# A change to a kernel

A Trainium2 kernel in Tile for eight cores. Each change is traced through the code before it is run; then its result is given, and at the end why.

## The inputs

From the reference program:

~~~python
kernel_name = 'mk_adj_ffn_d1_adj_r2_ceec9e'
~~~

The reference program's inputs, by name, type and shape, before any split over the cores:

~~~text
x: bfloat16 [8192, 128]
adj: bfloat16 [8192, 8192]
L0_gnn_W: bfloat16 [128, 128]
L0_gnn_B: bfloat16 [128]
L0_ffn_gate_w: bfloat16 [128, 16]
L0_ffn_gate_b: bfloat16 [16]
L0_ffn_w1: bfloat16 [16, 128, 256]
L0_ffn_b1: bfloat16 [16, 256]
L0_ffn_w2: bfloat16 [16, 256, 128]
L0_ffn_b2: bfloat16 [16, 128]
L0_ffn_gamma: bfloat16 [128]
L0_ffn_beta: bfloat16 [128]
~~~

## The kernel

This version passes the check below.

~~~python
import heapq
import math
import random
from contextlib import ExitStack
import numpy as np
from concourse import mybir
BF = mybir.dt.bfloat16
F16 = mybir.dt.float16
F32 = mybir.dt.float32
I16 = mybir.dt.int16
U16 = mybir.dt.uint16
U32 = mybir.dt.uint32
A = mybir.AluOpType
AF = mybir.ActivationFunctionType
N = 8192
D = 128
E = 16
F = 256
ROWS = [384, 384, 128, 128]
BASE = [sum(ROWS[:b]) for b in range(len(ROWS))]
NB = len(ROWS)
CJ = {384: 8, 128: 16}
SUB = 1
EPS = 1e-5
S = 4096.0
KREC = 32500.0
SQ2 = math.sqrt(2.0)
TUNE = dict(
    pre=6,
    rsq=[[2], [7], [9, 10], [12], [15, 16, 17, 18]],
    lead=[130, 50, -30, 140, 190],
    pc=[-330, -430, -150, 180],
    pl=[94, -152, -112, 334],
    fold=-280,
    bias=1.0,
    seed=32159,
    amp=0,
    v=3,
    r=8,
    x0=3,
    w=6,
    vp=[0, 15, 11, 21, 13, 14, 6, 18, 17, 20],
    vd=[12, 1, 5, 7, 9, 22],
    tp=[11, 12, 13, 14, 20, 18, 10, 17, 5, 3, 2, 16, 9, 7],
    xd=[11, 14, 8, 13, 0, 7, 23, 18, 17, 16],
)
class Plan:
    LAG = 0.16
    def __init__(self, slots):
        self.ops, self.free, self.rng = {}, dict(slots), random.Random(TUNE["seed"])
    def add(self, name, engines, deps, prio, emit, take=(), give=(), table=None, after=0.0, batch=None):
        assert name not in self.ops, name
        self.ops[name] = dict(name=name, engines=dict(engines), deps=list(deps), prio=prio, emit=emit, take=list(take),
                              give=list(give), table=table, after=after, batch=batch, key=(prio + TUNE["amp"] * self.rng.random(), len(self.ops)))
    def run(self):
        order, free, table, now = [], dict(self.free), None, 0.0
        warm, run_start, run_end = False, 0.0, -9.0
        unmet = {n: len(set(o["deps"])) for n, o in self.ops.items()}
        users = {n: [] for n in self.ops}
        idle, ready, left = {}, {}, {}
        events = [(0.0, 0, "go", None)]
        count = 1
        def post(t, kind, what):
            nonlocal count
            heapq.heappush(events, (t, count, kind, what))
            count += 1
        for n, o in self.ops.items():
            for d in set(o["deps"]):
                users[d].append(n)
            for e in o["engines"]:
                idle.setdefault(e, 0.0)
                ready.setdefault(e, {})
            if o["batch"] is not None:
                left.setdefault(o["batch"], set()).add(n)
            if not unmet[n]:
                post(o["after"], "ready", n)
        current = None
        todo = len(self.ops)
        while todo:
            assert events, ("stuck", now, [n for e in ready for n in ready[e]][:20], free)
            now = events[0][0]
            while events and events[0][0] <= now:
                _, _, kind, what = heapq.heappop(events)
                if kind == "ready":
                    for e in self.ops[what]["engines"]:
                        ready[e][what] = self.ops[what]
                elif kind == "slot":
                    free[what] += 1
            started = True
            while started:
                started = False
                for e in idle:
                    if idle[e] > now or not ready[e]:
                        continue
                    for o in sorted(ready[e].values(), key=lambda o: o["key"]):
                        if any(free[t] < o["take"].count(t) for t in o["take"]):
                            continue
                        dur, other = o["engines"][e], None
                        if len(o["engines"]) > 1:
                            for f, alt in o["engines"].items():
                                if f != e:
                                    queue = sum(p["engines"][f] for p in ready[f].values() if p["key"] < o["key"])
                                    if max(idle[f], now) + TUNE["bias"] * queue + alt < now + dur:
                                        other = f
                        if other is not None:
                            continue
                        if o["batch"] is not None and current != o["batch"]:
                            group = left[o["batch"]]
                            if current is not None or any(n not in ready[e] for n in group) or free["w"] < len(group):
                                continue
                        if o["table"] == 17 and current is not None:
                            continue
                        break
                    else:
                        continue
                    if o["batch"] is not None:
                        left[o["batch"]].discard(o["name"])
                        current = o["batch"] if left[o["batch"]] else None
                    if o["table"] is not None:
                        dur += 1.3 * (o["table"] != table)
                        table = o["table"]
                    if e == "PE":
                        gap = now - run_end
                        if gap > 3.4:
                            warm = False
                        if gap > 0.8:
                            run_start = now
                        warm = warm or now - run_start > 4.6
                        dur *= 1.0 if warm else 1.65
                        run_end = now + dur
                    end = now + dur
                    idle[e] = end
                    order.append((now, o, e))
                    todo -= 1
                    for f in o["engines"]:
                        del ready[f][o["name"]]
                    for t in o["take"]:
                        free[t] -= 1
                    post(end, "go", None)
                    for t in o["give"]:
                        post(end + self.LAG, "slot", t)
                    for n in users[o["name"]]:
                        unmet[n] -= 1
                        if not unmet[n]:
                            post(max(end + self.LAG, self.ops[n]["after"]), "ready", n)
                    started = True
        return order
def input_shard_spec():
    every = ("core_a", "core_b", "hbm")
    return {"adj": (every, None), "x": (every, None)}
def kernel(tc, ins, outs):
    nc = tc.nc
    out = outs[0]
    adj, x = ins["adj"], ins["x"]
    cmat_np = (np.eye(D) - 1.0 / D).astype(np.float32)
    dmat_np = np.eye(D, dtype=np.float32)
    dmat_np[D - 1, :] = -1.0
    dmat_np[D - 1, D - 1] = 0.0
    e127_np = np.zeros((1, D), np.float32)
    e127_np[0, D - 1] = 1.0
    sel_np = np.zeros((E, E, D), np.float32)
    for e in range(E):
        sel_np[e, e, :] = 1.0
    iota_np = np.broadcast_to(np.arange(E, dtype=np.uint32), (D, E)).copy()
    cmat_d = nc.inline_tensor(cmat_np, name="cmat_d")
    dmat_d = nc.inline_tensor(dmat_np, name="dmat_d")
    e127_d = nc.inline_tensor(e127_np, name="e127_d")
    sel_d = nc.inline_tensor(sel_np.reshape(E, E * D), name="sel_d")
    iota_d = nc.inline_tensor(iota_np, name="iota_d")
    ident_d = nc.inline_tensor(np.eye(D, dtype=np.float32), name="ident_d")
    gt_d = [nc.dram_tensor(f"gt_d{b}", [E, ROWS[b]], F16) for b in range(NB)]
    with ExitStack() as ctx:
        cp = ctx.enter_context(tc.sbuf_pool(name="consts", bufs=1))
        rp = ctx.enter_context(tc.sbuf_pool(name="rp", bufs=TUNE["r"]))
        ep = ctx.enter_context(tc.sbuf_pool(name="ep", bufs=TUNE["x0"]))
        wp = ctx.enter_context(tc.sbuf_pool(name="wp", bufs=TUNE["w"]))
        fp = ctx.enter_context(tc.sbuf_pool(name="fp", bufs=2))
        hp_ = ctx.enter_context(tc.sbuf_pool(name="hp_", bufs=3))
        sp = ctx.enter_context(tc.sbuf_pool(name="sp", bufs=3))
        pag = ctx.enter_context(tc.psum_pool(name="pag", bufs=1))
        pst = ctx.enter_context(tc.psum_pool(name="pst", bufs=2))
        ph = ctx.enter_context(tc.psum_pool(name="ph", bufs=4))
        po = ctx.enter_context(tc.psum_pool(name="po", bufs=1))
        def cj(b):
            return CJ[ROWS[b]]
        def load_chunk(b, c):
            r = rp.tile([128, cj(b), ROWS[b]], BF, name="r")
            w = cj(b) * 128
            nc.sync.dma_start_transpose(
                out=r[:], in_=adj[BASE[b]:BASE[b] + ROWS[b], c * w:(c + 1) * w])
            return r
        lctx = ExitStack()
        lnp = lctx.enter_context(tc.sbuf_pool(name="lnp", bufs=1))
        rtiles = {}
        w1 = lnp.tile([D, E, F], BF, name="w1")
        w2 = cp.tile([128, E, 2, D], BF, name="w2")
        xown = cp.tile([128, 8, D], BF, name="xown")
        xn = lnp.tile([128, 8, D], BF, name="xn")
        ymine = lnp.tile([128, 8, D], F16, name="ymine")
        y = cp.tile([128, 8, 8, D], F16, name="y")
        epsb = cp.tile([128, 1], F32, name="epsb")
        nc.vector.memset(epsb[:], EPS)
        warmup = cp.tile([128, 1], F32, name="warmup")
        nc.vector.memset(warmup[:], 1.0)
        cmat = cp.tile([D, D], BF, name="cmat")
        nc.gpsimd.dma_start(out=cmat[:], in_=cmat_d[:, :])
        dmat = cp.tile([D, D], BF, name="dmat")
        nc.gpsimd.dma_start(out=dmat[:], in_=dmat_d[:, :])
        e127 = cp.tile([1, D], BF, name="e127")
        nc.gpsimd.dma_start(out=e127[:], in_=e127_d[:, :])
        W = cp.tile([D, D], BF, name="W")
        nc.scalar.dma_start(out=W[:], in_=ins["L0_gnn_W"][:, :])
        gw = cp.tile([D, E], BF, name="gw")
        nc.scalar.dma_start(out=gw[:], in_=ins["L0_ffn_gate_w"][:, :])
        brow = cp.tile([1, D], BF, name="brow")
        nc.scalar.dma_start(out=brow[:], in_=ins["L0_gnn_B"][:].unsqueeze(0))
        gbb = cp.tile([128, E], F32, name="gbb")
        nc.gpsimd.dma_start(out=gbb[:], in_=ins["L0_ffn_gate_b"][:].partition_broadcast(128))
        iota = cp.tile([D, E], U32, name="iota")
        nc.scalar.dma_start(out=iota[:], in_=iota_d[:, :])
        ident = cp.tile([D, D], F32, name="ident")
        nc.scalar.dma_start(out=ident[:], in_=ident_d[:, :])
        b1 = cp.tile([D, F], F16, name="b1")
        nc.vector.memset(b1[:], 0.0)
        nc.gpsimd.dma_start(out=b1[0:E], in_=ins["L0_ffn_b1"][:, :])
        sel = cp.tile([D, E, D], F16, name="sel")
        nc.vector.memset(sel[:], 0.0)
        nc.gpsimd.dma_start(out=sel[0:E], in_=sel_d[:, :].rearrange("k (e m) -> k e m", e=E))
        b2 = cp.tile([D, D], F16, name="b2")
        nc.vector.memset(b2[:], 0.0)
        G = cp.tile([D, max(ROWS) // 128, D], F32, name="G")
        nc.vector.memset(G[:], 0.0)
        nc.gpsimd.dma_start(out=b2[0:E], in_=ins["L0_ffn_b2"][:, :])
        gam = cp.tile([128, D], F32, name="gam")
        nc.gpsimd.dma_start(out=gam[:], in_=ins["L0_ffn_gamma"][:].partition_broadcast(128))
        bet = cp.tile([128, D], F32, name="bet")
        nc.gpsimd.dma_start(out=bet[:], in_=ins["L0_ffn_beta"][:].partition_broadcast(128))
        def const(shape, v, dt, name):
            t = cp.tile(shape, dt, name=name)
            nc.gpsimd.memset(t[:], v)
            return t
        tiny = const([128, 1], 1e-6 / S, F32, "tiny")
        mhalf = const([128, 4], -0.5, F32, "mhalf")
        ee = const([128, 4], math.e, F32, "ee")
        zero = const([128, 1], 0.0, F32, "zero")
        offb = const([128, 1], SQ2 * 8.0 / S, F32, "offb")
        gbp = None
        env = {}
        plan = Plan(dict(r=TUNE["r"], x0=TUNE["x0"], w=TUNE["w"], agg=1, st=2, h=4, o=1, xg=2, hs=3, xrs=1, fin=1, ln=1))
        DVE, ACT, POOL, PE, SP = "DVE", "ACT", "POOL", "PE", "SP"
        VE = {DVE: nc.vector, POOL: nc.gpsimd}
        def tt2(n):
            return n / 1920 + 0.08
        def ts4(n):
            return n / 3840 + 0.08
        def p1(n):
            return n / 960 + 0.07
        def act(n):
            return n / 1200 + 0.1
        def pool(n):
            return n / 1150 + 0.1
        def mm(n, k=1):
            return k * n / 2000
        chunks = [(b, c) for b in range(NB) for c in range(64 // cj(b))]
        index = {k: i for i, k in enumerate(chunks)}
        rsq_of = {chunks[i]: (n, group[0]) for n, group in enumerate(TUNE["rsq"]) for i in group}
        def add_chunk(b, c):
            k, g = (b, c), 10 * index[(b, c)]
            shape = [128, cj(b), ROWS[b]]
            n = cj(b) * ROWS[b]
            def ld(e):
                env["r", k] = load_chunk(b, c)
            plan.add(("r", k), {SP: n / 1142 + 0.28}, plan_after(["recv2"], index[k]), g - 200, ld, take=["r"], after=1.5)
            rd = rdy[k] = plan_delay(("r", k), 2.0)
            if k in rsq_of:
                def rsq(e):
                    env["w", k] = wp.tile(shape, F16, name="w")
                    nc.scalar.activation(out=env["w", k][:], in_=env["r", k][:], func=AF.Abs_reciprocal_sqrt, scale=1.0 / S, bias=tiny[:])
                def uu(e):
                    nc.vector.tensor_tensor(out=env["r", k][:].bitcast(I16), in0=env["w", k][:], in1=env["w", k][:], op=A.mult)
                batch, first = rsq_of[k]
                plan.add(("rsq", k), {ACT: act(n) + 0.09}, [rd], 10 * first - TUNE["lead"][batch] + index[k] * 0.01, rsq, take=["w"], table=15, batch=batch)
                plan.add(("u", k), {DVE: tt2(n)}, [("rsq", k)], g + 1, uu)
                off, bias = S + 8.0, offb
            else:
                def x0(e):
                    env["x0", k] = ep.tile(shape, BF, name="x0")
                    VE[e].tensor_scalar(out=env["x0", k][:].bitcast(U16), in0=env["r", k][:].bitcast(U16), scalar1=-1.0, scalar2=KREC, op0=A.mult, op1=A.add)
                def t1(e):
                    nc.vector.tensor_tensor(out=env["r", k][:].bitcast(F16), in0=env["r", k][:], in1=env["x0", k][:], op=A.mult)
                def t2(e):
                    t = env["r", k][:].bitcast(F16)
                    VE[e].tensor_scalar(out=t, in0=t, scalar1=-S, scalar2=2.0017 * S, op0=A.mult, op1=A.add)
                def t3(e):
                    r = env["r", k][:]
                    nc.vector.tensor_tensor(out=r.bitcast(I16), in0=env["x0", k][:], in1=r.bitcast(F16), op=A.mult)
                plan.add(("x0", k), {DVE: ts4(n)} if index[k] in TUNE["xd"] else {POOL: pool(n)}, [rd], g, x0, take=["x0"])
                plan.add(("t1", k), {DVE: tt2(n)}, [("x0", k)], g + 1, t1)
                plan.add(("t2", k), {POOL: pool(n)} if index[k] in TUNE["tp"] else {DVE: ts4(n)}, [("t1", k)], g + 1, t2)
                plan.add(("u", k), {DVE: tt2(n)}, [("t2", k)], g + 1, t3, give=["x0"])
                off, bias = S, zero
            def v(e):
                u = env["r", k][:].bitcast(I16)
                VE[e].tensor_scalar(out=u, in0=u, scalar1=1.0, scalar2=-off, op0=A.mult, op1=A.add)
            def derf(e):
                if k not in rsq_of:
                    env["w", k] = wp.tile(shape, F16, name="w")
                nc.scalar.activation(out=env["w", k][:], in_=env["r", k][:].bitcast(U16), func=AF.Derivative_Erf, scale=SQ2 / S, bias=bias[:])
            def mms(e):
                if c == 0:
                    env["agg", b] = pag.tile([128, ROWS[b]], F32, name="agg")
                if k == chunks[-1]:
                    nc.gpsimd.tensor_copy(out=mine1[:, W1COLS:W1COLS + 1], in_=env["w", k][:, 0, 0:1])
                for i in range(cj(b)):
                    jt = c * cj(b) + i
                    nc.tensor.matmul(out=env["agg", b][:], lhsT=y[:, jt // 8, jt % 8, :], rhs=env["w", k][:, i, :], start=(jt == 0), stop=(jt == 63))
            either = {DVE: ts4(n), POOL: pool(n)}
            if index[k] in TUNE["vp"] + TUNE["vd"]:
                del either[DVE if index[k] in TUNE["vp"] else POOL]
            plan.add(("v", k), either, [("u", k)], g + 1 + TUNE["v"], v)
            plan.add(("derf", k), {ACT: act(n) + 0.09}, [("v", k)], g + 2, derf, take=[] if k in rsq_of else ["w"], give=["r"], table=17)
            prev = [("mm", chunks[index[k] - 1])] if c else []
            plan.add(("mm", k), {PE: mm(ROWS[b], cj(b)) + 0.05}, [("derf", k)] + prev + ["recv"], g + 3, mms,
                     take=["agg"] if c == 0 else [], give=["w"])
        def plan_delay(name, d):
            plan.add(("lag", name), {("lag", name): d}, [name], 0, lambda e: None)
            return ("lag", name)
        def plan_after(names, k):
            return [] if k < TUNE["pre"] else names
        def add_ln1():
            st8 = cp.tile([128, 8, 6], F32, name="st8")
            mv8 = cp.tile([128, 8, 2], F32, name="mv8")
            rs8 = cp.tile([128, 8], F32, name="rs8")
            nm8 = cp.tile([128, 8], F32, name="nm8")
            def ldxn(e):
                nc.sync.dma_start(out=xn[:], in_=x[:, :].rearrange("(t p) d -> p t d", p=128))
            def bn(e):
                for t in range(8):
                    nc.vector.bn_stats(out=st8[:, t, :], in_=xn[:, t, :])
                for t in range(8):
                    nc.vector.bn_aggr(out=mv8[:, t, :], in_=st8[:, t, :])
            def rstd(e):
                nc.gpsimd.memset(ymine[:, :, D - 1:], 1.0)
                nc.scalar.activation(out=rs8[:], in_=mv8[:, :, 1], func=AF.Abs_reciprocal_sqrt, bias=epsb[:])
            def ln(e):
                nc.vector.scalar_tensor_tensor(out=nm8[:], in0=mv8[:, :, 0], scalar=-1.0, in1=rs8[:], op0=A.mult, op1=A.mult)
                for t in range(8):
                    nc.vector.tensor_scalar(out=ymine[:, t, :D - 1], in0=xn[:, t, :D - 1], scalar1=rs8[:, t:t + 1], scalar2=nm8[:, t:t + 1], op0=A.mult, op1=A.add)
            def send(e):
                gather(y, ymine, "R p t d -> S p R t d")
            plan.add("xn", {SP: 1.46}, [], -2000, ldxn, after=1.5)
            plan.add("bn", {DVE: 2.3}, [plan_delay("xn", 2.0)], -900, bn)
            plan.add("rstd", {ACT: 0.2}, ["bn"], -900, rstd, table=15)
            plan.add("ln", {DVE: 1.2}, ["rstd"], -900, ln)
            plan.add("consts", {SP: 1.1}, [("r", chunks[0])], -1500, lambda e: None)
            plan.add("send", {POOL: 0.5}, ["ln"] + [rdy[k] for k in chunks[:TUNE["pre"]]], -900, send)
            plan.add("recv", {("none", "y"): 6.5}, ["send"], 0, lambda e: None)
            plan.add("recv2", {("none", "y"): 1.1}, ["recv"], 0, lambda e: None)
        def add_fold():
            def ldw1(e):
                nc.sync.dma_start(out=w1[:], in_=ins["L0_ffn_w1"][:, :, :].rearrange("e d f -> d e f"))
            def ldxo(e):
                for b in range(NB):
                    ns = ROWS[b] // 128
                    nc.sync.dma_start(
                        out=xown[:, BASE[b] // 128:BASE[b] // 128 + ns, :],
                        in_=x[BASE[b]:BASE[b] + ROWS[b], :].rearrange("(p s) d -> p s d", s=ns))
            def ldw2(e):
                nc.sync.dma_start(out=w2[:], in_=ins["L0_ffn_w2"][:, :, :].rearrange("e (f g) h -> f e g h", g=2))
            plan.add("w1", {SP: 3.2}, [("r", chunks[6])], -200, ldw1)
            plan.add("xo", {SP: 1.2}, ["w1"], -200, ldxo)
            plan.add("w2", {SP: 3.2}, [("r", chunks[7])], -200, ldw2)
            w1d, xod, w2d = plan_delay("w1", 2.0), plan_delay("xo", 2.0), plan_delay("w2", 2.0)
            env["Wc"] = cp.tile([D, D], F32, name="Wc")
            env["gwc"] = cp.tile([D, E], F32, name="gwc")
            env["w1c"] = cp.tile([D, E, 2, 128], F16, name="w1c")
            def wps(e):
                env["wps"] = po.tile([D, D], F32, name="wps", tag="o")
                nc.tensor.matmul(out=env["wps"][:], lhsT=dmat[:], rhs=W[:], start=True, stop=False)
                nc.tensor.matmul(out=env["wps"][:], lhsT=e127[:], rhs=brow[:], start=False, stop=True)
            def wev(e):
                nc.scalar.activation(out=env["Wc"][:], in_=env["wps"][:], func=AF.Copy, scale=math.sqrt(math.pi) / 2)
            def gps(e):
                env["gps"] = po.tile([D, E], F32, name="gps", tag="o")
                nc.tensor.matmul(out=env["gps"][:], lhsT=cmat[:], rhs=gw[:], start=True, stop=True)
            def gev(e):
                nc.vector.tensor_copy(out=env["gwc"][:], in_=env["gps"][:])
            plan.add("wps", {PE: 0.3}, [], 0, wps, take=["o"], after=9.0)
            plan.add("wev", {ACT: 0.2}, ["wps"], 0, wev, give=["o"])
            plan.add("gps", {PE: 0.3}, ["wev"], 0, gps, take=["o"])
            plan.add("gev", {DVE: 0.1}, ["gps"], 0, gev, give=["o"])
            def b1s(e):
                nc.gpsimd.tensor_scalar(out=b1[:], in0=b1[:], scalar1=1.0 / D, scalar2=0.0, op0=A.mult, op1=A.add)
            plan.add("b1s", {POOL: 0.4}, [], 0, b1s, after=6.0)
            def p1f(k):
                def f(e):
                    env["p1", k] = ph.tile([D, 2, F], F32, name="p1", tag="h")
                    for j in range(2):
                        nc.tensor.matmul(out=env["p1", k][:, j, :], lhsT=cmat[:], rhs=w1[:, 2 * k + j, :], start=True, stop=False)
                        nc.tensor.matmul(out=env["p1", k][:, j, :], lhsT=sel[:, 2 * k + j, :], rhs=b1[:], start=False, stop=True)
                return f
            def p1e(k):
                def f(e):
                    o, i = env["w1c"][:, 2 * k:2 * k + 2, :, :], env["p1", k][:].rearrange("d e (p g) -> d e g p", g=2)
                    if e == ACT:
                        nc.scalar.activation(out=o, in_=i, func=AF.Copy)
                    else:
                        nc.vector.tensor_copy(out=o, in_=i)
                return f
            for k in range(E // 2):
                plan.add(("p1", k), {PE: 0.6}, [w1d, "b1s"], TUNE["fold"] + k, p1f(k), take=["h"])
                plan.add(("p1e", k), {ACT: 0.48, DVE: 0.61}, [("p1", k)], TUNE["fold"] + k, p1e(k), give=["h"])
            def fold_end(e):
                nonlocal gbp
                lctx.close()
                gbp = ctx.enter_context(tc.sbuf_pool(name="gbp", bufs=1))
            plan.add("folded", {"none": 0.01}, [("p1e", k) for k in range(E // 2)], 0, fold_end)
            return xod, w2d
        W1COLS = BASE[NB - 1]
        mine1 = cp.tile([128, W1COLS + 2], BF, name="mine1")
        mine2 = cp.tile([128, 1024 - W1COLS], BF, name="mine2")
        nc.gpsimd.memset(mine1[:, W1COLS + 1:], 0.0)
        def add_ffn(b, xod, w2d):
            last = b == NB - 1
            R = ROWS[b]
            ns = R // 128
            s0 = BASE[b] // 128
            p0 = 10 * (index[(b, 0)] + 64 // cj(b))
            pc = p0 + TUNE["pc"][b]
            pl = p0 + TUNE["pl"][b]
            T = {}
            def al(key, shape, dt, bufs=None, pool=sp):
                T[key] = pool.tile(shape, dt, name=key) if bufs is None else pool.tile(shape, dt, name=key, bufs=bufs)
                return T[key]
            def st(name, engines, deps, emit, pr=0.0, take=(), give=()):
                plan.add((name, b), engines, [d if not (isinstance(d, str) and (d, b) in plan.ops) else (d, b) for d in deps], pr, emit, take=take, give=give)
            def f_aggs(e):
                o = al("aggs", [128, R], F32, bufs=1)
                if e == ACT:
                    nc.scalar.activation(out=o[:], in_=env["agg", b][:], func=AF.Copy)
                else:
                    nc.vector.tensor_copy(out=o[:], in_=env["agg", b][:])
            st("aggs", {ACT: act(R), DVE: p1(R)}, [("mm", chunks[index[(b, 0)] + 64 // cj(b) - 1])], f_aggs, pc, give=["agg"])
            def f_x1p(e):
                T["x1p"] = pst.tile([128, ns, D], F32, name="x1p", tag="st")
                for s in range(ns):
                    nc.tensor.matmul(out=T["x1p"][:, s, :], lhsT=T["aggs"][:, s::ns], rhs=env["Wc"][:], start=True, stop=True)
            st("x1p", {PE: 0.3 * ns}, ["aggs", "wev"], f_x1p, pc, take=["st"])
            def f_x1(e):
                al("x1", [128, ns, D], F32)
                nc.vector.tensor_tensor(out=T["x1"][:], in0=T["x1p"][:], in1=xown[:, s0:s0 + ns, :], op=A.add)
            st("x1", {DVE: p1(R)}, ["x1p", xod], f_x1, pc, give=["st"])
            def f_xr(e):
                T["xr"] = pst.tile([128, ns, 128], F32, name="xr", tag="st")
                for s in range(ns):
                    nc.tensor.transpose(out=T["xr"][:, s, :], in_=T["x1"][:, s, :], identity=ident[:])
            st("xr", {PE: 0.25 * ns}, ["x1"], f_xr, pc, take=["st"])
            def f_xrs(e):
                al("xrs", [128, ns, 128], F32, bufs=1)
                if e == ACT:
                    nc.scalar.activation(out=T["xrs"][:], in_=T["xr"][:], func=AF.Copy)
                else:
                    nc.vector.tensor_copy(out=T["xrs"][:], in_=T["xr"][:])
            st("xrs", {ACT: act(R), DVE: p1(R)}, ["xr"], f_xrs, pc, take=["xrs"], give=["st"])
            def f_lg(e):
                T["lg"] = pst.tile([128, ns, E], F32, name="lg", tag="st")
                for s in range(ns):
                    nc.tensor.matmul(out=T["lg"][:, s, :], lhsT=T["xrs"][:, s, :], rhs=env["gwc"][:], start=True, stop=True)
            st("lg", {PE: 0.35 * ns}, ["xrs", "gev"], f_lg, pc, take=["st"], give=["xrs"])
            def stats_ops(src, tag, shift, deps, pr):
                def f_bn(e):
                    a = al(tag + "st", [128, ns, 6], F32)
                    m = al(tag + "mv", [128, ns, 2], F32)
                    for s in range(ns):
                        nc.vector.bn_stats(out=a[:, s, :], in_=T[src][:, s, :])
                    for s in range(ns):
                        nc.vector.bn_aggr(out=m[:, s, :], in_=a[:, s, :])
                    rs = al(tag + "rs", [128, ns], F32)
                    nc.vector.tensor_scalar(out=rs[:], in0=m[:, :, 1], scalar1=EPS, scalar2=None, op0=A.add)
                def f_pow(e):
                    nc.gpsimd.tensor_tensor(out=T[tag + "rs"][:], in0=T[tag + "rs"][:], in1=mhalf[:, 0:ns], op=A.pow)
                def f_nm(e):
                    nm = al(tag + "nm", [128, ns], F32)
                    VE[e].tensor_tensor(out=nm[:], in0=T[tag + "mv"][:, :, 0], in1=T[tag + "rs"][:], op=A.mult)
                    VE[e].tensor_scalar(out=nm[:], in0=nm[:], scalar1=-1.0, scalar2=shift, op0=A.mult, op1=A.add)
                st(tag + "bn", {DVE: 0.28 * ns + 0.3}, deps, f_bn, pr)
                st(tag + "pow", {POOL: 0.3 + 0.2 * ns}, [tag + "bn"], f_pow, pr)
                st(tag + "nm", {DVE: 0.3, POOL: 0.35}, [tag + "pow"], f_nm, pr)
            stats_ops("x1", "a", 1.0, ["x1"], pc)
            def f_h2(s):
                def f(e):
                    if s == 0:
                        al("h2", [128, ns, D], F32)
                    VE[e].tensor_scalar(out=T["h2"][:, s, :], in0=T["x1"][:, s, :], scalar1=T["ars"][:, s:s + 1], scalar2=T["anm"][:, s:s + 1], op0=A.mult, op1=A.add)
                return f
            for s in range(ns):
                st("h2%d" % s, {DVE: 0.26, POOL: 0.43}, ["anm"] + (["h20"] if s else []), f_h2(s), pc + 1)
            def f_top(e):
                lgs = al("lgs", [128, ns, E], F32)
                m8 = al("m8", [128, ns, 8], F32)
                for s in range(ns):
                    nc.vector.scalar_tensor_tensor(out=lgs[:, s, :], in0=T["lg"][:, s, :], scalar=T["ars"][:, s:s + 1], in1=gbb[:], op0=A.mult, op1=A.add)
                for s in range(ns):
                    nc.vector.max(out=m8[:, s, :], in_=lgs[:, s, :])
                pe = al("pe", [128, ns], F32)
                nc.vector.tensor_tensor(out=pe[:], in0=m8[:, :, 1], in1=m8[:, :, 0], op=A.subtract)
            def f_idx(e):
                i8 = al("i8", [128, ns, 8], U32)
                for s in range(ns):
                    nc.vector.max_index(out=i8[:, s, :], in_max=T["m8"][:, s, :], in_values=T["lgs"][:, s, :])
                oh = al("oh", [128, ns, 2, E], F32)
                nc.vector.tensor_tensor(out=oh[:], in0=iota[:].unsqueeze(1).unsqueeze(1).to_broadcast([128, ns, 2, E]),
                                        in1=i8[:, :, 0:2].unsqueeze(3).to_broadcast([128, ns, 2, E]), op=A.is_equal)
            def f_pp(e):
                nc.gpsimd.tensor_tensor(out=T["pe"][:], in0=ee[:, 0:ns], in1=T["pe"][:], op=A.pow)
            def f_G(e):
                for s in range(ns):
                    nc.vector.scalar_tensor_tensor(out=G[:, s, 0:E], in0=T["oh"][:, s, 1, :], scalar=T["pe"][:, s:s + 1], in1=T["oh"][:, s, 0, :], op0=A.mult, op1=A.add)
            def f_gT(e):
                T["gT"] = pst.tile([128, ns, 128], F32, name="gT", tag="st")
                for s in range(ns):
                    nc.tensor.transpose(out=T["gT"][:, s, :], in_=G[:, s, :], identity=ident[:])
            def f_GT(e):
                GT = al("GT", [128, R], F16)
                i = T["gT"][:].rearrange("e s q -> e (s q)")
                if e == ACT:
                    nc.scalar.activation(out=GT[:], in_=i, func=AF.Copy)
                else:
                    nc.vector.tensor_copy(out=GT[:], in_=i)
            def f_inv(e):
                inv = al("inv", [128, ns], F32)
                nc.vector.tensor_scalar(out=inv[:], in0=T["pe"][:], scalar1=1.0, scalar2=None, op0=A.add)
                nc.vector.reciprocal(out=inv[:], in_=inv[:])
            st("top", {DVE: 0.22 * ns + 0.2}, ["lg", "apow"], f_top, pc, give=["st"])
            st("pp", {POOL: 0.3 + 0.2 * ns}, ["top"], f_pp, pc)
            st("idx", {DVE: 0.1 * ns + 0.3}, ["top"], f_idx, pc)
            st("G", {DVE: 0.1 * ns + 0.1}, ["idx", "pp"], f_G, pc)
            st("gT", {PE: 0.22 * ns}, ["G"], f_gT, pc, take=["st"])
            st("GT", {DVE: p1(R), ACT: act(R)}, ["gT"], f_GT, pc, give=["st"])
            st("inv", {DVE: 0.2}, ["pp"], f_inv, pl)
            def f_hT(e):
                T["hT"] = pst.tile([128, ns, 128], F32, name="hT", tag="st")
                for s in range(ns):
                    nc.tensor.transpose(out=T["hT"][:, s, :], in_=T["h2"][:, s, :], identity=ident[:])
            def f_hTh(e):
                hTh = al("hTh", [128, R], F16)
                i = T["hT"][:].rearrange("p s q -> p (s q)")
                if e == ACT:
                    nc.scalar.activation(out=hTh[:], in_=i, func=AF.Copy)
                else:
                    nc.vector.tensor_copy(out=hTh[:], in_=i)
            st("hT", {PE: 0.25 * ns}, ["h2%d" % s for s in range(ns)], f_hT, pc + 2, take=["st"])
            st("hTh", {ACT: act(R), DVE: p1(R)}, ["hT"], f_hTh, pc + 2, give=["st"])
            def f_x1b(e):
                VE[e].tensor_tensor(out=T["x1"][:], in0=T["x1"][:], in1=bet[:].unsqueeze(1).to_broadcast([128, ns, D]), op=A.add)
            st("x1b", {POOL: R * 2.4 / 960 + 0.1}, ["xr"] + ["h2%d" % s for s in range(ns)], f_x1b, pl)
            if last:
                def f_warm(e):
                    T["warm"] = ph.tile([128, 512], F32, name="warm", tag="h")
                    for _ in range(8):
                        nc.tensor.matmul(out=T["warm"][:], lhsT=cmat[:], rhs=w2[:, 0:2], start=True, stop=True)
                st("warm", {PE: 3.0}, ["lg"], f_warm, pc, take=["h"], give=["h"])
                gready = "GT"
            else:
                def f_gd(e):
                    nc.sync.dma_start(out=gt_d[b][:, :], in_=T["GT"][0:E, :])
                def f_GB(e):
                    T["GB"] = gbp.tile([128, E, R], F16, name="GB")
                    nc.sync.dma_start(out=T["GB"][:], in_=gt_d[b][:, :].rearrange("e r -> (e r)").partition_broadcast(128).rearrange("p (e r) -> p e r", e=E))
                st("gd", {SP: 0.1}, ["GT", "folded"], f_gd, pc)
                gdd = plan_delay(("gd", b), 2.4)
                st("GBd", {SP: E * R * 256 / 3.4e5 + 0.1}, [gdd] + ([("xg", b - 1, E // 2 - 1)] if b else []), f_GB, pc)
                plan.add(("GB", b), {("none", "GB"): 2.0}, [("GBd", b)], 0, lambda e: None)
                gready = "GB"
            FB = 2 if R <= 256 else 1
            def f_ob(e):
                T["ops"] = po.tile([D, R], F32, name="ops", tag="o")
                nc.tensor.matmul(out=T["ops"][:], lhsT=b2[:], rhs=T["GT"][:], start=True, stop=False)
            st("ob", {PE: mm(R)}, ["GT"], f_ob, pl - 1, take=["o"])
            def f_gb(g):
                def f(e):
                    T["gb", g] = ph.tile([128, 2, R], F32, name="gb", tag="h")
                    for k in range(2):
                        nc.tensor.matmul(out=T["gb", g][:, k, :], lhsT=sel[:, 2 * g + k, :], rhs=T["GT"][:], start=True, stop=True)
                return f
            def f_xg(g):
                def f(e):
                    T["xg", g] = fp.tile([128, 2, R], F16, name="xg")
                    i = T["gb", g][:] if last else T["GB"][:, 2 * g:2 * g + 2, :]
                    nc.vector.tensor_tensor(out=T["xg", g][:], in0=i, in1=T["hTh"][:].unsqueeze(1).to_broadcast([128, 2, R]), op=A.mult)
                return f
            def f_hp(x_, f0):
                def f(e):
                    hp = T["hp", x_, f0] = ph.tile([128, FB, R], F32, name="hp", tag="h")
                    for j in range(FB):
                        nc.tensor.matmul(out=hp[:, j, :], lhsT=env["w1c"][:, x_, f0 + j, :], rhs=T["xg", x_ // 2][:, x_ % 2, :], start=True, stop=True)
                return f
            def f_re(x_, f0):
                def f(e):
                    h = T["hs", x_, f0] = hp_.tile([128, FB, R], BF, name="h")
                    if e == DVE:
                        nc.vector.tensor_scalar(out=h[:], in0=T["hp", x_, f0][:], scalar1=0.0, scalar2=None, op0=A.max)
                    else:
                        nc.scalar.activation(out=h[:], in_=T["hp", x_, f0][:], func=AF.Relu)
                return f
            def f_mo(x_, f0):
                def f(e):
                    for j in range(FB):
                        nc.tensor.matmul(out=T["ops"][:], lhsT=w2[:, x_, f0 + j, :], rhs=T["hs", x_, f0][:, j, :], start=False, stop=(x_ == E - 1 and f0 + j == 1))
                return f
            prev = ("ob", b)
            for g in range(E // 2):
                pg = pl + 4 * g
                if last:
                    plan.add(("gb", b, g), {PE: mm(R, 2)}, [("GT", b)], pg, f_gb(g), take=["h"])
                plan.add(("xg", b, g), {DVE: p1(2 * R) if last else tt2(2 * R)}, [("gb", b, g) if last else (gready, b), ("hTh", b)], pg, f_xg(g), take=["xg"], give=["h"] if last else [])
                hps = [(2 * g + k, f0) for k in range(2) for f0 in range(0, 2, FB)]
                for i, (x_, f0) in enumerate(hps):
                    plan.add(("hp", b, x_, f0), {PE: mm(R, FB)}, [("xg", b, g), "folded"], pg + 1, f_hp(x_, f0), take=["h"], give=["xg"] if i == len(hps) - 1 else [])
                    plan.add(("re", b, x_, f0), {ACT: act(FB * R) - 0.05, DVE: p1(FB * R)}, [("hp", b, x_, f0)], pg, f_re(x_, f0), take=["hs"], give=["h"])
                    plan.add(("ou", b, x_, f0), {PE: mm(R, FB)}, [("re", b, x_, f0), prev, w2d], pg, f_mo(x_, f0), give=["hs"])
                    prev = ("ou", b, x_, f0)
            def f_osb(e):
                al("osb", [D, R], F32, bufs=1)
                if e == ACT:
                    nc.scalar.activation(out=T["osb"][:], in_=T["ops"][:], func=AF.Copy)
                else:
                    nc.vector.tensor_copy(out=T["osb"][:], in_=T["ops"][:])
            def f_mo2(e):
                T["mo"] = pst.tile([128, ns, D], F32, name="mo", tag="st")
                for s in range(ns):
                    nc.tensor.transpose(out=T["mo"][:, s, :], in_=T["osb"][:, s * 128:(s + 1) * 128], identity=ident[:])
            def f_yy(e):
                al("yy", [128, ns, D], F32, bufs=1)
                for s in range(ns):
                    nc.vector.scalar_tensor_tensor(out=T["yy"][:, s, :], in0=T["mo"][:, s, :], scalar=T["inv"][:, s:s + 1], in1=T["h2"][:, s, :], op0=A.mult, op1=A.add)
            pf = pl + 33
            st("osb", {ACT: act(R), DVE: p1(R)}, [prev], f_osb, pf, take=["fin"], give=["o"])
            st("mo", {PE: 0.25 * ns}, ["osb"], f_mo2, pf, take=["st"])
            st("yy", {DVE: 0.2 * ns}, ["mo", "inv"], f_yy, pf, give=["st"])
            stats_ops("yy", "b", 0.0, ["yy"], pf)
            def f_z(s):
                def f(e):
                    VE[e].tensor_scalar(out=T["yy"][:, s, :], in0=T["yy"][:, s, :], scalar1=T["brs"][:, s:s + 1], scalar2=T["bnm"][:, s:s + 1], op0=A.mult, op1=A.add)
                return f
            for s in range(ns):
                st("z%d" % s, {DVE: 0.26, POOL: 0.43}, ["bnm"], f_z(s), pf)
            def f_ga(e):
                VE[e].tensor_tensor(out=T["yy"][:], in0=T["yy"][:], in1=gam[:].unsqueeze(1).to_broadcast([128, ns, D]), op=A.mult)
            def f_fin(e):
                m, c0 = (mine2, s0 * D - W1COLS) if last else (mine1, s0 * D)
                VE[e].tensor_tensor(out=m[:, c0:c0 + ns * D], in0=T["yy"][:].rearrange("p s d -> p (s d)"), in1=T["x1"][:].rearrange("p s d -> p (s d)"), op=A.add)
            both = {DVE: p1(R), POOL: R * 2.4 / 960 + 0.1}
            st("ga", both, ["z%d" % s for s in range(ns)], f_ga, pf)
            st("fin", both, ["ga", "x1b"], f_fin, pf, give=["fin"])
        def gather(every, mine, repeat="R p f -> S p R f"):
            with tc.collective(replica_groups=[list(range(8))], shared_outs=[every[:]], sems=1) as cc:
                (recv,) = cc.sems
                cc.remote_dma_broadcast_einops(every[:], mine[:], remote_sem=recv, repeat=repeat)
                cc.wait_inc(recv, 16, acquire=[every[:]])
        def store(every, b, c0):
            ns = ROWS[b] // 128
            for rr in range(2):
                eng = nc.sync if rr or b < NB - 1 else nc.scalar
                ov = out[:, :].rearrange("(r q) d -> r q d", r=8)[rr * 4:(rr + 1) * 4, BASE[b]:BASE[b] + ROWS[b], :].rearrange("r (p s) d -> p r (s d)", s=ns)
                eng.dma_start(out=ov, in_=every[:, rr * 4:(rr + 1) * 4, c0:c0 + ns * D])
        def gather1(e):
            env["every1"] = gbp.tile([128, 8, W1COLS + 2], BF, name="every1")
            gather(env["every1"], mine1)
        def stores1(e):
            for b in range(NB - 1):
                store(env["every1"], b, BASE[b])
        rdy = {}
        for k in chunks:
            add_chunk(*k)
        add_ln1()
        xod, w2d = add_fold()
        for b in range(NB):
            add_ffn(b, xod, w2d)
        plan.add("gather1", {POOL: 1.0}, [("fin", b) for b in range(NB - 1)] + [("mm", chunks[-1]), ("pp", NB - 1)], 5000, gather1)
        plan.add("stores1", {"out": 5.0}, ["gather1"], 5000, stores1)
        ET = mybir.EngineType
        with tc.manual_schedule(engines={ET.Activation, ET.DVE, ET.PE, ET.Pool, ET.SP}):
            nc.scalar.activation(out=warmup[:], in_=warmup[:], func=AF.Abs_reciprocal_sqrt, bias=epsb[:])
            for t, o, e in plan.run():
                o["emit"](e)
        every2 = gbp.tile([128, 8, 1024 - W1COLS], BF, name="every2")
        gather(every2, mine2)
        store(every2, NB - 1, 0)
~~~

## The check

Each version is built for the chip and then run in the instruction-level simulator with its race detector on. The run must end, and the outputs must be finite and agree with the reference within bounds. A version can fail by a data race, a semaphore race, a deadlock, NaN or inf, wrong values, a read of memory that it has not written, or a refusal by the build. The simulator fills memory that was never written with NaN and refuses most reads of bytes that still belong to an earlier tile. Tile gives a tile its slot at its first write; tiles of one tag take their slots in the order in which the code first writes them, while other ready work may be reordered; a deadlock over slots is found when the kernel is built.

## Change 1, to the kernel above

~~~diff
--- before.py
+++ after.py
@@ -29,7 +29,7 @@
     pre=6,
     rsq=[[2], [7], [9, 10], [12], [15, 16, 17, 18]],
     lead=[130, 50, -30, 140, 190],
-    pc=[-330, -430, -150, 180],
+    pc=[-330, -430, -150, -60],
     pl=[94, -152, -112, 334],
     fold=-280,
     bias=1.0,
@@ -43,6 +43,7 @@
     vd=[12, 1, 5, 7, 9, 22],
     tp=[11, 12, 13, 14, 20, 18, 10, 17, 5, 3, 2, 16, 9, 7],
     xd=[11, 14, 8, 13, 0, 7, 23, 18, 17, 16],
+    gath=[[0], [1], [2], [3]],
 )
 class Plan:
     LAG = 0.16
@@ -309,8 +310,6 @@
             def mms(e):
                 if c == 0:
                     env["agg", b] = pag.tile([128, ROWS[b]], F32, name="agg")
-                if k == chunks[-1]:
-                    nc.gpsimd.tensor_copy(out=mine1[:, W1COLS:W1COLS + 1], in_=env["w", k][:, 0, 0:1])
                 for i in range(cj(b)):
                     jt = c * cj(b) + i
                     nc.tensor.matmul(out=env["agg", b][:], lhsT=y[:, jt // 8, jt % 8, :], rhs=env["w", k][:, i, :], start=(jt == 0), stop=(jt == 63))
@@ -416,10 +415,10 @@
                 gbp = ctx.enter_context(tc.sbuf_pool(name="gbp", bufs=1))
             plan.add("folded", {"none": 0.01}, [("p1e", k) for k in range(E // 2)], 0, fold_end)
             return xod, w2d
-        W1COLS = BASE[NB - 1]
-        mine1 = cp.tile([128, W1COLS + 2], BF, name="mine1")
-        mine2 = cp.tile([128, 1024 - W1COLS], BF, name="mine2")
-        nc.gpsimd.memset(mine1[:, W1COLS + 1:], 0.0)
+        groups = TUNE["gath"]
+        group_of = {b: (n, BASE[b] - BASE[group[0]]) for n, group in enumerate(groups) for b in group}
+        cols = [sum(ROWS[b] for b in group) for group in groups]
+        mine = [cp.tile([128, c], BF, name=f"mine{n}") for n, c in enumerate(cols)]
         def add_ffn(b, xod, w2d):
             last = b == NB - 1
             R = ROWS[b]
@@ -432,8 +431,8 @@
             def al(key, shape, dt, bufs=None, pool=sp):
                 T[key] = pool.tile(shape, dt, name=key) if bufs is None else pool.tile(shape, dt, name=key, bufs=bufs)
                 return T[key]
-            def st(name, engines, deps, emit, pr=0.0, take=(), give=()):
-                plan.add((name, b), engines, [d if not (isinstance(d, str) and (d, b) in plan.ops) else (d, b) for d in deps], pr, emit, take=take, give=give)
+            def st(name, engines, deps, emit, pr=0.0, take=(), give=(), table=None):
+                plan.add((name, b), engines, [d if not (isinstance(d, str) and (d, b) in plan.ops) else (d, b) for d in deps], pr, emit, take=take, give=give, table=table)
             def f_aggs(e):
                 o = al("aggs", [128, R], F32, bufs=1)
                 if e == ACT:
@@ -476,16 +475,26 @@
                     for s in range(ns):
                         nc.vector.bn_aggr(out=m[:, s, :], in_=a[:, s, :])
                     rs = al(tag + "rs", [128, ns], F32)
-                    nc.vector.tensor_scalar(out=rs[:], in0=m[:, :, 1], scalar1=EPS, scalar2=None, op0=A.add)
+                    if not last:
+                        nc.vector.tensor_scalar(out=rs[:], in0=m[:, :, 1], scalar1=EPS, scalar2=None, op0=A.add)
                 def f_pow(e):
+                    if last:
+                        nc.scalar.activation(out=T[tag + "rs"][:], in_=T[tag + "mv"][:, :, 1], func=AF.Abs_reciprocal_sqrt, bias=epsb[:])
+                        return
                     nc.gpsimd.tensor_tensor(out=T[tag + "rs"][:], in0=T[tag + "rs"][:], in1=mhalf[:, 0:ns], op=A.pow)
                 def f_nm(e):
                     nm = al(tag + "nm", [128, ns], F32)
+                    if e == DVE and not shift:
+                        nc.vector.scalar_tensor_tensor(out=nm[:], in0=T[tag + "mv"][:, :, 0], scalar=-1.0, in1=T[tag + "rs"][:], op0=A.mult, op1=A.mult)
+                        return
                     VE[e].tensor_tensor(out=nm[:], in0=T[tag + "mv"][:, :, 0], in1=T[tag + "rs"][:], op=A.mult)
                     VE[e].tensor_scalar(out=nm[:], in0=nm[:], scalar1=-1.0, scalar2=shift, op0=A.mult, op1=A.add)
                 st(tag + "bn", {DVE: 0.28 * ns + 0.3}, deps, f_bn, pr)
-                st(tag + "pow", {POOL: 0.3 + 0.2 * ns}, [tag + "bn"], f_pow, pr)
-                st(tag + "nm", {DVE: 0.3, POOL: 0.35}, [tag + "pow"], f_nm, pr)
+                if last:
+                    st(tag + "pow", {ACT: 0.25}, [tag + "bn"] + [("derf", k) for k in chunks], f_pow, pr, table=15)
+                else:
+                    st(tag + "pow", {POOL: 0.3 + 0.2 * ns}, [tag + "bn"], f_pow, pr)
+                st(tag + "nm", {DVE: 0.15 if not shift else 0.3, POOL: 0.4}, [tag + "pow"], f_nm, pr)
             stats_ops("x1", "a", 1.0, ["x1"], pc)
             def f_h2(s):
                 def f(e):
@@ -648,8 +657,8 @@
             def f_ga(e):
                 VE[e].tensor_tensor(out=T["yy"][:], in0=T["yy"][:], in1=gam[:].unsqueeze(1).to_broadcast([128, ns, D]), op=A.mult)
             def f_fin(e):
-                m, c0 = (mine2, s0 * D - W1COLS) if last else (mine1, s0 * D)
-                VE[e].tensor_tensor(out=m[:, c0:c0 + ns * D], in0=T["yy"][:].rearrange("p s d -> p (s d)"), in1=T["x1"][:].rearrange("p s d -> p (s d)"), op=A.add)
+                n, c0 = group_of[b]
+                VE[e].tensor_tensor(out=mine[n][:, c0:c0 + ns * D], in0=T["yy"][:].rearrange("p s d -> p (s d)"), in1=T["x1"][:].rearrange("p s d -> p (s d)"), op=A.add)
             both = {DVE: p1(R), POOL: R * 2.4 / 960 + 0.1}
             st("ga", both, ["z%d" % s for s in range(ns)], f_ga, pf)
             st("fin", both, ["ga", "x1b"], f_fin, pf, give=["fin"])
@@ -658,18 +667,19 @@
                 (recv,) = cc.sems
                 cc.remote_dma_broadcast_einops(every[:], mine[:], remote_sem=recv, repeat=repeat)
                 cc.wait_inc(recv, 16, acquire=[every[:]])
-        def store(every, b, c0):
-            ns = ROWS[b] // 128
-            for rr in range(2):
-                eng = nc.sync if rr or b < NB - 1 else nc.scalar
-                ov = out[:, :].rearrange("(r q) d -> r q d", r=8)[rr * 4:(rr + 1) * 4, BASE[b]:BASE[b] + ROWS[b], :].rearrange("r (p s) d -> p r (s d)", s=ns)
-                eng.dma_start(out=ov, in_=every[:, rr * 4:(rr + 1) * 4, c0:c0 + ns * D])
-        def gather1(e):
-            env["every1"] = gbp.tile([128, 8, W1COLS + 2], BF, name="every1")
-            gather(env["every1"], mine1)
-        def stores1(e):
-            for b in range(NB - 1):
-                store(env["every1"], b, BASE[b])
+        def send_out(n):
+            def f(e):
+                env["every", n] = gbp.tile([128, 8, cols[n]], BF, name=f"every{n}")
+                gather(env["every", n], mine[n])
+            return f
+        def store(n):
+            def f(e):
+                for b in groups[n]:
+                    ns, c0 = ROWS[b] // 128, group_of[b][1]
+                    for rr in range(2):
+                        ov = out[:, :].rearrange("(r q) d -> r q d", r=8)[rr * 4:(rr + 1) * 4, BASE[b]:BASE[b] + ROWS[b], :].rearrange("r (p s) d -> p r (s d)", s=ns)
+                        nc.sync.dma_start(out=ov, in_=env["every", n][:, rr * 4:(rr + 1) * 4, c0:c0 + ns * D])
+            return f
         rdy = {}
         for k in chunks:
             add_chunk(*k)
@@ -677,13 +687,13 @@
         xod, w2d = add_fold()
         for b in range(NB):
             add_ffn(b, xod, w2d)
-        plan.add("gather1", {POOL: 1.0}, [("fin", b) for b in range(NB - 1)] + [("mm", chunks[-1]), ("pp", NB - 1)], 5000, gather1)
-        plan.add("stores1", {"out": 5.0}, ["gather1"], 5000, stores1)
+        for n, group in enumerate(groups):
+            deps = [("fin", b) for b in group] if NB - 1 not in group else [("fin", b) for b in group[:-1]] + [("bpow", NB - 1), ("x1b", NB - 1)]
+            plan.add(("gather", n), {POOL: 0.6}, deps + [("mm", chunks[-1])] + ([("arrived", n - 1)] if n else []), 5000 + n, send_out(n))
+            plan.add(("arrived", n), {"DMA": cols[n] / 176 + 0.2}, [("gather", n)] + [("fin", b) for b in group], n, lambda e: None)
+            plan.add(("out", n), {"DMA": sum(2.38 if ROWS[b] == 384 else 1.46 * ROWS[b] / 256 + 0.73 for b in group)}, [plan_delay(("arrived", n), 1.2)], n, store(n))
         ET = mybir.EngineType
         with tc.manual_schedule(engines={ET.Activation, ET.DVE, ET.PE, ET.Pool, ET.SP}):
             nc.scalar.activation(out=warmup[:], in_=warmup[:], func=AF.Abs_reciprocal_sqrt, bias=epsb[:])
             for t, o, e in plan.run():
                 o["emit"](e)
-        every2 = gbp.tile([128, 8, 1024 - W1COLS], BF, name="every2")
-        gather(every2, mine2)
-        store(every2, NB - 1, 0)
~~~

### Trace

1. The hunks, in order.
 - `pc` for block 3 goes from 180 to -60, which changes only plan priorities.
 - `gath=[[0], [1], [2], [3]]` is new.
 - `mms` loses the Pool copy into column `W1COLS` of `mine1`.
 - `mine1` and `mine2` become `mine[n]`, [128, 384], [128, 384], [128, 128], [128, 128] in BF. The Pool memset of the last padding column goes.
 - `st` gains `table`.
 - `stats_ops` computes `rs` for block 3 with an ACT `Abs_reciprocal_sqrt`. `nm` gets a fused DVE form when `shift` is 0.
 - `f_fin` writes `mine[n][:, c0:c0 + ns * D]`.
 - `every{n}` tiles come from `gbp`, and the stores go to the SP queue.
 - The plan gets `("gather", n)`, `("arrived", n)` and `("out", n)`. The gather and store after the scheduled region are removed.

2. Indices of `mine`. `group_of` is {0:(0,0), 1:(1,0), 2:(2,0), 3:(3,0)}. For block 0, ns = 3, so columns 0:384 of a 384-wide tile are written. For block 3, ns = 1, so 0:128 of 128. Every column has a writer, `f_fin`, and the removed padding columns are named nowhere any more. Shapes close.

3. Space. `every0`..`every3` take 8 * (384 + 384 + 128 + 128) * 2 = 16384 bytes per partition. The former pair took 8 * 898 * 2 + 8 * 128 * 2 = 16416. The `mine` tiles lose four bytes. No growth.

4. ACT `rs`. In block 3 `f_bn` only creates the `rs` tile. `f_pow` writes all [128, 1] of it from `mv[:, :, 1]`, written by `bn_aggr`, with `bias=epsb[:]`. Does anything read `rs` sooner? `f_top`, `f_h2`, `f_nm` and `f_z` depend on `apow`, `anm`, `bpow` or `bnm`, so the write comes first. The value is 1/sqrt(var + EPS), as with the pow form. The operands are SBUF fp32, legal for ScalarE.

5. Fused `nm`. (mean * -1) * rs equals -(mean * rs) + 0, the same result for `shift` 0.0. The tag "a" has shift 1.0 and keeps the two-instruction form. The operands are [128, ns] in SBUF starting at partition 0, so the quadrants agree.

6. Plan cycles. `apow` of block 3 depends on every `derf`. Every `derf` depends on its `v` and `w` slots, and `w` slots are returned by `mm`. No `derf` or `mm` depends on block 3's FFN, so the new edge closes no cycle. `bpow` depends on the same, already satisfied. The table field is 15 without a batch, which does not block on `current`.

7. Gather dependencies by hand. For n = 0: `[("fin", 0)]`, the last `mm`. For n = 1: `("fin", 1)`, the last `mm`, `("arrived", 0)`. For n = 2: `("fin", 2)` and `("arrived", 1)`. For n = 3, `NB - 1` is in the group, so the list is `[("fin", b) for b in group[:-1]]`, which is empty, plus `("bpow", 3)`, `("x1b", 3)`, the last `mm` and `("arrived", 2)`. `("fin", 3)` is absent; it stands only in `("arrived", 3)`, a plan entry whose emit is `lambda e: None`.

8. Is the order gather 3 then fin 3 possible in the emitted program? `order.append((now, o, e))` takes operations at their planned start, and `for t, o, e in plan.run(): o["emit"](e)` emits them so. After `bpow` ends at time T, `bnm` becomes ready at T + 0.16, then `z0`, `ga`, `fin` each follow. With the plan's costs: `bnm` 0.15, lag 0.16, `z0` 0.26, lag, `ga` p1(128) = 0.20, lag. So `fin` starts near T + 1.25. Gather 3 is ready at T + 0.16 if the other dependencies are met.

9. Can the low priority 5003 hold it back? At T + 0.16 Pool has `bnm` at 0.4 and DVE has it at 0.15; with DVE free, the `other` test skips `bnm` on Pool, and the loop goes on to the next ready entry, which is the gather. Similarly `z0` at 0.43 against 0.26 and `ga` at 0.42 against 0.20 go to DVE. Pool has little left to do at the tail, so it takes the gather.

10. Can `("arrived", 2)` delay it past `fin` 3? After the last `mm` at time 0, with blocks 0 to 2 finished: gather 0 ends near 0.8, arrived 0 near 3.3, gather 1 near 4.1, arrived 1 near 6.6. Then `out` 0 and perhaps `out` 1 occupy "DMA" ahead of arrived 2 through their lower keys, to about 11.3. Arrived 2 ends near 12.3. Block 3 meanwhile runs aggs, x1p, x1, stats, apow with its table switch, top, pp, G, gT, GT: roughly 6 us. Then come eight expert pairs, near 6 us (PE alone has about 5), then osb, mo, yy and bbn near 2. So T is near 14 and `fin` near 15. The gather is released by `bpow`, in front of `fin`. These figures are estimates and the margin is around 2 us, so the order is likely, not certain.

11. What follows. `send_out(3)` emits `gather(env["every", 3], mine[3])`, which reads `mine[3][:]` by `cc.remote_dma_broadcast_einops`. The only writer of `mine[3]` in the file is `f_fin` for b = 3. Dependencies are taken from the traced access history, so a read traced before the write can gain no edge from that write; instead the later `fin` gets a write-after-read edge behind the gather. The broadcast therefore sources 128 columns that nothing has written. No memset of `mine` precedes it.

12. Could the collective read its source late, at issue of its trigger? The body enqueues the broadcast and `cc.wait_inc(recv, 16, acquire=[every[:]])` in the same emit; no later trigger is printed, and `arrived` emits nothing. The printed lines offer no second point at which the data is taken.

13. Remaining places. `("out", n)` depends on `arrived` n, and `store` reads `every{n}` after its gather. The receive semaphore is a separate one for each `tc.collective` in this kernel. All stores on SP write disjoint row ranges of `out`. `x1b` writes `x1` before `fin` reads it. These close.

14. Weighing. Gathers 0, 1 and 2 each wait for `fin`. Gather 3 does not, and the plan most probably places it before the only write of its source. The first failure expected is a read of never written memory in `mine[3]`; NaN in the output or a build refusal over a tile without a slot are the secondary forms. The passing route is a plan in which Pool or the DMA chain holds gather 3 beyond the start of `fin`.

Verdict before the run: it reads memory that it has not written, or goes out of bounds (chance of passing: 13 in 100).

### Result

The version read memory that it had not written, or went out of bounds.

~~~text
concourse.bass_interp.WorkerFailure: Worker process crashed during simulation: 2 (exit code 1), 3 (exit code 1), 4 (exit code 1), 5 (exit code 1), 6 (exit code 1), 7 (exit code 1)
Worker 2 raised RuntimeError: Attempt to read data for sbuf tensor mine3_186 (id: 37) accessed memory that's uninitialized
(The other workers' errors are in this exception's `raised`, and on stderr.)
~~~

## Trying a fix

Steps 7, 8 and 11 found this fault: worker 2's uninitialized `mine3_186` is `mine[3]`, read by `("gather", 3)`, whose `deps` omit `("fin", 3)`. A repair must emit the broadcast after `f_fin`; the `deps` line supplies that for every grouping.

~~~diff
--- before.py
+++ after.py
@@ -689,5 +689,5 @@
             add_ffn(b, xod, w2d)
         for n, group in enumerate(groups):
-            deps = [("fin", b) for b in group] if NB - 1 not in group else [("fin", b) for b in group[:-1]] + [("bpow", NB - 1), ("x1b", NB - 1)]
+            deps = [("fin", b) for b in group]
             plan.add(("gather", n), {POOL: 0.6}, deps + [("mm", chunks[-1])] + ([("arrived", n - 1)] if n else []), 5000 + n, send_out(n))
             plan.add(("arrived", n), {"DMA": cols[n] / 176 + 0.2}, [("gather", n)] + [("fin", b) for b in group], n, lambda e: None)
~~~

Every broadcast is now emitted after all writers of its source, so Tile sees the write before the read and makes the send wait. `fin` 3 already follows `x1b` and `bpow`, and needs no gather, so no plan cycle appears. No tile or semaphore is added. The remaining risk is a second fault in the fourth gather's arrival or its store, or in the removed copy that tied sends to the last chunk. The first three gathers have the same form, which favours a pass. Chance of passing: 86 in 100.

The patched version passed the check.

The pass confirms that naming `("fin", b)` for each block of the group is enough for the check; the patched version was not run on a chip. The patch cures the fault by putting the broadcast after the write of its source. It gives up the placement of gather 3 right after `bpow`, while the four separate gathers and the ACT `rs` stay. The printed code shows no other place to mend.

## Why change 1 failed

Instructions are traced in the order in which `plan.run()` returns them, and a read traced first gets no edge from a later write. That rule comes from the code and the message. Before the change `gather1` named `fin` of blocks 0 to 2, and `gather(every2, mine2)` stood after the whole planned loop, so both sources were written first.

On a chip the output would be wrong too (not run): by the code, the broadcast would push stale bytes, and `store(3)` would put them in block 3's rows on every core.

The trace in hindsight. Steps 7, 8 and 11 decided the case, and what they say of gather 3 holds. Step 7's list for n = 2 leaves out the last `mm`, which that gather also names; the case did not turn on it. Recounted: 16384 against 16416 bytes in step 3, `fin` about 1.25 after `bpow` ends in step 8, and arrived 2 near 12.3 in step 10 under its stated start all hold.

Step 10's block 3 duration, its assumption that blocks 0 to 2 were finished, and step 9's idle Pool were guesses. The result agrees with the order they favoured. It also settles step 12: the source was read before any write. The secondary forms in step 14, NaN or a build refusal, were not what appeared, and the patched version met no second fault.

To carry over. When a hand-made plan emits instructions in its own order, check that each collective's dependencies, directly or through other entries, put it after every write of its source buffer; evaluate slices such as `group[:-1]` for a group of one.
